# A change to a kernel

A Trainium2 kernel in raw Bass for eight cores. Each change is traced through the code before it is run; then its result is given, and at the end why.

## The inputs

The reference program's inputs, by name, type and shape, before any split over the cores:

~~~text
x: float32 [32, 64, 256]
ctx_2048: float32 [32, 64, 256]
itok_BxS_0_1023: int32 [32, 64]
g_xattn: float32 [4]
g_ffn: float32 [4]
L0_xattn_ln_w: float32 [256]
L0_xattn_ln_b: float32 [256]
L0_xattn_wq: float32 [2048, 256]
L0_xattn_wq_scale: float32 []
L0_xattn_q_in_scale: float32 [256]
L0_xattn_wqx: float32 [2048, 256]
L0_xattn_wqx_scale: float32 []
L0_xattn_qx_in_scale: float32 [256]
L0_xattn_wk: float32 [1024, 256]
L0_xattn_wk_scale: float32 []
L0_xattn_k_in_scale: float32 [256]
L0_xattn_wv: float32 [1024, 256]
L0_xattn_wv_scale: float32 []
L0_xattn_v_in_scale: float32 [256]
L0_xattn_w_kv_x: float32 [2048, 256]
L0_xattn_qln_w: float32 [128]
L0_xattn_qln_b: float32 [128]
L0_xattn_kln_w: float32 [128]
L0_xattn_kln_b: float32 [128]
L0_xattn_qxln_w: float32 [128]
L0_xattn_qxln_b: float32 [128]
L0_xattn_kxln_w: float32 [128]
L0_xattn_kxln_b: float32 [128]
L0_xattn_wproj: float32 [256, 4096]
L0_xattn_proj_w_scale: float32 []
L0_xattn_proj_in_scale: float32 []
L0_xattn_proj_smooth: float32 [4096]
L0_ffn_gate_w: float32 [32, 256]
L0_ffn_wg: float32 [32, 256, 176]
L0_ffn_wu: float32 [32, 256, 176]
L0_ffn_wd: float32 [32, 176, 256]
L0_ffn_swg: float32 [256, 352]
L0_ffn_swu: float32 [256, 352]
L0_ffn_swd: float32 [352, 256]
L1_xattn_q_w: float32 [256, 256]
L1_xattn_q_b: float32 [256]
L1_xattn_k_w: float32 [256, 256]
L1_xattn_k_b: float32 [256]
L1_xattn_v_w: float32 [256, 256]
L1_xattn_v_b: float32 [256]
L1_xattn_k_img_w: float32 [256, 256]
L1_xattn_k_img_b: float32 [256]
L1_xattn_v_img_w: float32 [256, 256]
L1_xattn_v_img_b: float32 [256]
L1_xattn_o_w: float32 [256, 256]
L1_xattn_o_b: float32 [256]
L1_xattn_norm_q_w: float32 [256]
L1_xattn_norm_k_w: float32 [256]
L1_xattn_norm_k_img_w: float32 [256]
L1_ffn_W_up: float32 [1024, 256]
L1_ffn_W_gate: float32 [1024, 256]
L1_ffn_W_down: float32 [256, 1024]
L2_xattn_Wq: float32 [256, 256]
L2_xattn_bq: float32 [256]
L2_xattn_Wkv: float32 [256, 512]
L2_xattn_bkv: float32 [512]
L2_xattn_Wp: float32 [256, 256]
L2_xattn_bp: float32 [256]
L2_ffn_gate_w: float32 [1024, 256]
L2_ffn_gate_b: float32 [1024]
L2_ffn_val_w: float32 [1024, 256]
L2_ffn_val_b: float32 [1024]
L2_ffn_out_w: float32 [256, 1024]
L2_ffn_out_b: float32 [256]
L3_xattn_W_kvc: float32 [256, 64]
L3_xattn_W_dq: float32 [256, 96]
L3_xattn_W_uq: float32 [96, 2048]
L3_xattn_W_qr: float32 [96, 1024]
L3_xattn_W_uk: float32 [64, 2048]
L3_xattn_W_kr: float32 [64, 64]
L3_xattn_W_uv: float32 [64, 2048]
L3_xattn_W_o: float32 [2048, 256]
L3_ffn_w_gate: float32 [1024, 256]
L3_ffn_w_up: float32 [1024, 256]
L3_ffn_w_down: float32 [256, 1024]
~~~

## The kernel

This version passes the check below. Parts that the changes do not touch are left out, as marked.

~~~python
import numpy as np
from contextlib import ExitStack
import concourse.bass as bass
from concourse import mybir
# ... lines 5 to 10 stand in the diff
AX = mybir.AxisListType
P = 128
CORES = 8
B_ALL, S, D = 32, 64, 256
B = B_ALL // CORES
T = B * S
NT = T // P
T_KEYS = B_ALL * S
NT_KEYS = T_KEYS // P
KD = D // P
BPT = P // S
DEPTH = 2
LN_EPS = 1e-5
ROUND = 1.5 * 2.0 ** 23
class Stage:
    used = []
    def __init__(self, nc, name):
# ... lines 28 to 33 left out
    def sb(self, name, shape, dt=F32):
        return self.ctx.enter_context(self.nc.sbuf_tensor(f"{self.name}_{name}", shape, dt))
    def ps(self, name, shape, dt=F32):
        return self.ctx.enter_context(self.nc.psum_tensor(f"{self.name}_{name}", shape, dt))
    def sem(self, name):
        s = self.sem_ctx.enter_context(self.nc.semaphore(f"{self.name}_{name}"))
        self.sems.append(s)
        return s
# ... lines 42 to 51 left out
class Steps:
    def __init__(self, eng, sem, first=0):
        self.eng, self.sem, self.first, self.count = eng, sem, first, 0
    def __call__(self, ins):
        self.count += 1
        ins.then_inc(self.sem, 1)
        self.eng.wait_ge(self.sem, self.first + self.count)
def tile_cols(n, size=P):
    return slice(n * size, (n + 1) * size)
SMALL = (("ln_w", KD), ("ln_b", KD), ("s_in", 4 * KD), ("w_s", 4), ("smooth", 32), ("proj", 2), ("head_ln", 8), ("gates", 8), ("l1x_gain", 2 * KD))
def small_columns(name):
    names = [n for n, _ in SMALL]
    first = sum(width for _, width in SMALL[:names.index(name)])
    return slice(first, first + SMALL[names.index(name)][1])
# ... lines 66 to 73 left out
ROPE = 64
def rope_table():
    half = ROPE // 2
# ... lines 77 to 81 left out
def fp8_round(nc, link, y, yb, step, out):
    link(nc.vector.tensor_scalar(yb, y, FP8_MAX, -FP8_MAX, ALU.min, ALU.max))
    link(nc.vector.tensor_scalar(step.bitcast(U16), yb.bitcast(U16), 0x7F80, None, ALU.bitwise_and))
    link(nc.vector.tensor_scalar(step, step, 2.0 ** -6, ROUND * 2.0 ** -3, ALU.max, ALU.mult))
# ... lines 86 to 114 left out
def in_turn(steps, order, units):
    furthest, nearest = (f(ahead for _, ahead, *_ in order) for f in (max, min))
    for m in range(-furthest, units - nearest):
        for name, ahead, *part in order:
            if 0 <= m + ahead < units:
                steps[name](m + ahead, *part)
L0_TENSOR_ORDER = (("turn_normal", 1), ("project", 2, 1), ("turn_probs", 0), ("score", 1), ("mix", 0), ("out", -1), ("project", 3, 0))
L0_SCALAR_ORDER = (("turned", 1), ("copy_probs", 0), ("normals", 2, 0), ("exp", 1), ("normals", 2, 1), ("scale_out", 0))
L0_VECTOR_ORDER = (("count", 2, 0), ("quantise", -1), ("shifts", 2, 0), ("count", 2, 1), ("soft", 1), ("shifts", 2, 1), ("norm_probs", 1))
def l0_xattn(nc, a, env):
    HD = P
    NG, BLOCKS = a["l0_w"].shape[0], a["l0_w"].shape[3]
    HP = (BLOCKS - 4) // 2
    SCALE = float(1.0 / np.sqrt(HD))
    X, HT, CT, ident = env.X, env.HT, env.CT, env.ident
    NORMS = HP + 1
    UNITS = NG * NT
# ... lines 132 to 134 left out
    with ExitStack() as hold:
        sb = lambda name, shape, dt=F32: hold.enter_context(nc.sbuf_tensor(f"l0x_{name}", shape, dt))
# ... lines 137 to 147 left out
        with Stage(nc, "l0x") as st:
            first, second = RowNorm(st, "first"), RowNorm(st, "second")
# ... lines 150 to 159 left out
            stats, mv, var, rstd, shift = st.sb("stats", [P, 6, 6]), st.sb("mv", [P, 6, 2]), st.sb("var", [P, 6]), st.sb("rstd", [P, 6]), st.sb("shift", [P, 6])
# ... lines 161 to 163 left out
            top, total, tinv = (st.sb(s, [P, 2 * BPT]) for s in ("top", "total", "tinv"))
            y, cat = st.sb("y", [P, 2 * HP, P]), st.sb("cat", [P, DEPTH, 2 * HP, P])
            yb, pow2 = (st.sb(s, [P, 2 * HP, P], BF16) for s in ("yb", "pow2"))
            ps = st.ps("ps", [P, 8, 512])
            ps_ab = ps[:, 0:2, :].rearrange("p a (j c) -> p a j c", c=P)
            ps_n = ps[:, 2:4, :].rearrange("p b c -> p (b c)").rearrange("p (j c) -> p j c", c=P)
            ps_s = ps[:, 4, 0:2 * BPT * S].rearrange("p (a b t) -> p a b t", a=2, b=BPT)
            ps_p = ps[:, 5, 0:2 * P].rearrange("p (a c) -> p a c", a=2)
            ps_o = ps[:, 5:5 + BPT, 2 * P:2 * P + 2 * HP * S].rearrange("p b (c s) -> p b c s", s=S)
            ps_y = ps[:, 7, :].rearrange("p (n d) -> p n d", d=D)
            ps_h = ps[:, 7, :].rearrange("p (k n t) -> p k n t", k=KD, n=NT)
            names = ("ab_made", "counted", "aggregated", "prob_step", "var_made", "rstd_made", "shift_made", "normal_made", "n_turned", "qk_copied",
                     "scores_made", "soft_step", "exp_made", "probs_made", "p_turned", "p_copied", "o_made", "o_scaled", "y_step", "cat_made", "y_made", "added")
            sems = {s: st.sem(s) for s in names}
            g = lambda s: sems[s]
            of = lambda att: slice(att * NORMS, (att + 1) * NORMS)
            tile = lambda m: slice(m % NT * P, (m % NT + 1) * P)
            with st.block() as block:
                @block.sync
                def _(sp):
# ... lines 184 to 190 left out
                    sp.dma_start(CT[:, :, T:T_KEYS], ctxT[:, :, T:T_KEYS]).then_inc(rest_loaded, 16)
# ... lines 192 to 196 left out
                def _(pool):
# ... lines 198 to 206 left out
                    first.power(nc, env, pool)
                    second.power(nc, env, pool)
                    for m in range(UNITS):
# ... lines 210 to 213 left out
                def _(pe):
# ... lines 215 to 240 left out
                    def score(m):
                        pe.wait_ge(g("qk_copied"), m + 1)
                        pe.wait_ge(g("soft_step"), 2 * m)
                        for att in range(2):
                            for b in range(BPT):
                                ins = mm(ps_s[:, att, b, :], qT[:, att, b].rearrange("p h s -> p (h s)"), kT[:, att, b * S:(b + 1) * S], start=True, stop=True)
# ... lines 247 to 253 left out
                    def mix(m):
# ... lines 255 to 259 left out
                        ins.then_inc(g("o_made"), 1)
# ... lines 261 to 275 left out
                def _(act):
                    def normals(m, att):
                        act.wait_ge(g("shift_made"), 2 * m + att + 1)
# ... lines 279 to 283 left out
                        if att == 0 and m >= VALUES:
                            act.wait_ge(g("o_made"), m - VALUES + 1)
                        ins = nc.scalar.copy(value[:, m % VALUES, att, :], ps_ab[:, att, HP + 1, :])
                        ins.then_inc(g("normal_made"), 1)
                    def turned(m):
                        act.wait_ge(g("n_turned"), m + 1)
                        act.wait_ge(g("scores_made"), m)
                        for att in range(2):
                            w = ln[:, 2 * att, :]
                            nc.scalar.activation(qT[:, att], ps_n[:, 3 * att:3 * att + HP, :].rearrange("p h (b s) -> p b h s", b=BPT), ACT.Identity,
                                                 scale=w[:, 0:1], bias=w[:, 1:2])
# ... lines 295 to 297 left out
                    def exp(m):
                        act.wait_ge(g("soft_step"), 2 * m + 2)
                        nc.scalar.activation(scores[:], scores[:], ACT.Exp, scale=SCALE).then_inc(g("exp_made"), 1)
# ... lines 301 to 303 left out
                    def scale_out(m):
                        act.wait_ge(g("o_made"), m + 1)
                        act.wait_ge(g("cat_made"), m)
                        for c in range(2 * HP):
                            ins = nc.scalar.activation(y[:, c, :].rearrange("p (b s) -> p b s", s=S), ps_o[:, :, c, :], ACT.Copy,
                                                       scale=inv_smooth[:, c // HP, m // NT, c % HP:c % HP + 1])
# ... lines 310 to 320 left out
                    for k in range(KD):
                        nc.scalar.activation(HT[:, k, :], ps_h[:, k].rearrange("p n t -> p (n t)"), ACT.Identity,
                                             scale=ln_w[:, k:k + 1], bias=ln_b[:, k:k + 1]).then_inc(HT_made, 1)
                    act.wait_ge(HT_made, KD)
                    act.wait_ge(scales_made, 1)
                    def scale_in(j):
                        for k in range(KD):
                            nc.scalar.activation(x_in[:, j, k, :], HT[:, k, :], ACT.Copy, scale=inv[:, j, k:k + 1]).then_inc(x_scaled, 1)
                    scale_in(0)
                    for j in range(len(LIN)):
# ... lines 331 to 333 left out
                        for k in range(KD):
                            nc.scalar.activation(xs[:, j, k, :], x_in[:, j, k, :], ACT.Copy, scale=s_out[:, j, k:k + 1]).then_inc(xs_made, 1)
                    in_turn({"normals": normals, "turned": turned, "exp": exp, "copy_probs": copy_probs, "scale_out": scale_out}, L0_SCALAR_ORDER, UNITS)
                @block.vector
                def _(dve):
# ... lines 339 to 349 left out
                    def shifts(m, att):
# ... lines 351 to 353 left out
                        nc.vector.scalar_tensor_tensor(out=shift[:, of(att)], in0=mv[:, of(att), 0], scalar=-1.0, in1=rstd[:, of(att)],
                                                       op0=ALU.mult, op1=ALU.mult).then_inc(g("shift_made"), 1)
# ... lines 356 to 361 left out
                    def norm_probs(m):
                        dve.wait_ge(g("exp_made"), m + 1)
# ... lines 364 to 368 left out
                        tt(flat(probs[:]), flat(scores[:]), tinv[:].unsqueeze(2).to_broadcast([P, 2 * BPT, S]), ALU.mult).then_inc(g("probs_made"), 1)
                    def quantise(m):
                        dve.wait_ge(g("o_scaled"), m + 1)
                        link = Steps(dve, g("y_step"), FP8_LINKS * m)
                        fl = lambda v: v.rearrange("p c t -> p (c t)")
                        if m >= DEPTH:
                            dve.wait_ge(g("y_made"), m - DEPTH + 1)
                        fp8_round(nc, link, fl(y[:]), fl(yb[:]), fl(pow2[:]), fl(cat[:, m % DEPTH])).then_inc(g("cat_made"), 1)
# ... lines 377 to 379 left out
                    for n in range(NT):
                        first.apply(nc, dve, h[:, n, :], X, n).then_inc(h_made, 1)
# ... lines 382 to 391 left out
                    nc.vector.tensor_tensor(s_out[:], s_in.rearrange("p (j k) -> p j k", k=KD), w_s.unsqueeze(2).to_broadcast([P, len(LIN), KD]), ALU.mult).then_inc(scales_made, 1)
# ... lines 393 to 398 left out
                    dve.wait_ge(g("y_made"), UNITS)
# ... lines 400 to 423 left out
    link(nc.vector.scalar_tensor_tensor(out=x, in0=work, scalar=c, in1=x, op0=ALU.mult, op1=ALU.add))
    link(nc.vector.scalar_tensor_tensor(out=out, in0=work, scalar=-c, in1=x, op0=ALU.mult, op1=ALU.add))
# ... lines 426 to 435 left out
SUM_PIECES = 8
# ... lines 437 to 447 left out
class Ahead:
    def __init__(self, nc, a, env, sb):
        self.nc, self.a, self.env = nc, a, env
        self.w_v, self.w_k, self.k_bias, self.v_bias = sb("w_v", [P, KD, D]), sb("w_k", [P, KD, D]), sb("k_bias", [P, D]), sb("v_bias", [P, KD])
        self.stage = sb("stage", [P, 4, T_KEYS])
        self.rounded, self.mx = sb("rounded", [P, T_KEYS], BF16), sb("mx", [P, MX_WIDE], BF16)
# ... lines 454 to 459 left out
        self.sums, self.inv = sb("w_sums", [P, SUM_PIECES, 6]), sb("w_inv", [P, 6])
# ... lines 461 to 463 left out
        self.sem = {name: env.sem(f"ahead_{name}") for name in names}
    def banks(self, st):
        self.ps, self.ps_t = st.ps("ps_ahead", [P, DEPTH, V_CHUNK]), st.ps("ps_turn", [P, 8, P], BF16)
# ... lines 467 to 471 left out
    def load(self, sp):
        a, g, env = self.a, self.sem, self.env
        H = a["l1f_downT"].shape[0]
        for j, w in enumerate(("up", "gate")):
            sp.dma_start(env.l1f_up[:, :, j * H:(j + 1) * H], a[f"l1f_{w}T"].rearrange("(k p) h -> p k h", p=P)).then_inc(g["l1f_loaded"], 16)
# ... lines 477 to 488 left out
    def sync(self, sp, b):
# ... lines 490 to 493 left out
        for j, at in enumerate(L2F_LOADS_AT):
            if b == at:
                if j < 2:
                    sp.wait_ge(g["v_rounded"], 2 * (j + 1))
                else:
                    sp.wait_ge(g["whole"], 8)
# ... lines 500 to 533 left out
    TOTALS = ((0, 3), (3, 5), (5, 6))
    def total(self, pe, i):
        first, last = self.TOTALS[i]
        pe.wait_ge(self.sem["summed"], 2 * last)
# ... lines 538 to 566 left out
        for o, first in enumerate(ROUND_VALUES_AT):
# ... lines 568 to 571 left out
    def copy_values(self, act, ps, i):
        o, c = divmod(i, T_KEYS // V_CHUNK)
        act.wait_ge(self.sem["v_made"], i + 1)
        self.nc.scalar.activation(self.stage[:, o, c * V_CHUNK:(c + 1) * V_CHUNK], ps[:, i % DEPTH, :], ACT.Identity,
                                  bias=self.v_bias[:, o:o + 1]).then_inc(self.sem["v_copied"], 1)
    def half_values(self, o, half):
        return self.stage[:, o, half * MX_WIDE:(half + 1) * MX_WIDE]
    def shift_values(self, act, o, half):
# ... lines 580 to 583 left out
        self.nc.scalar.activation(v, v, ACT.Identity, scale=self.v_inv[:, o:o + 1], bias=self.shifts[:, 0:1]).then_inc(self.sem["v_shifted"], 1)
    def whole_values(self, act, o, half):
# ... lines 586 to 588 left out
        self.nc.scalar.activation(self.rounded[:, half * MX_WIDE:(half + 1) * MX_WIDE], self.half_values(o, half), ACT.Identity,
                                  bias=self.shifts[:, 1:2]).then_inc(self.sem["v_rounded"], 1)
    def ternary(self, i):
        env, j = self.env, i
        H = env.l1f_up.shape[2] // 2
# ... lines 594 to 599 left out
    def round_ternary(self, act, j, step, half):
# ... lines 601 to 604 left out
        if step == 0:
            act.wait_ge(g["scaled"], 1 + (j >= 3) + (j == 5))
            self.nc.scalar.activation(w, w, ACT.Copy, scale=self.inv[:, j:j + 1]).then_inc(g[f"ternary{j}"], 1)
        elif step == 1:
            act.wait_ge(g["cleared"], 3)
            act.wait_ge(g[f"ternary{j}"], half + 1)
            self.nc.scalar.activation(w, w, ACT.Identity, bias=self.shifts[:, 0:1]).then_inc(g[f"ternary{j}"], 1)
        else:
            act.wait_ge(g[f"ternary{j}"], half + 3)
            self.nc.scalar.activation(out, w, ACT.Sign, bias=self.shifts[:, 1:2]).then_inc(g["whole"], 1)
    def magnitude(self, act, j, step):
# ... lines 616 to 618 left out
        each, width = SUM_PIECES // w.shape[1], w.shape[1] * w.shape[2] // SUM_PIECES
        act.wait_ge(g["summed"], 2 * j + step)
# ... lines 621 to 623 left out
        ins.then_inc(g["summed"], 1)
    def copy(self, act, kind, i):
        env = self.env
# ... lines 627 to 640 left out
        for o, first in enumerate(ROUND_VALUES_AT):
# ... lines 642 to 651 left out
    def scale(self, dve, i):
        g, env = self.sem, self.env
        first, last = self.TOTALS[i]
# ... lines 655 to 658 left out
        add, floor = (1e-8, 0.0) if i == 0 else (0.0, 1e-5)
        link = Steps(dve, g["gamma_step"], 2 * i)
        link(self.nc.vector.tensor_scalar(gamma, self.ps[:, 1, 0:last - first], 1.0 / count, add, ALU.mult, ALU.add))
        link(self.nc.vector.tensor_scalar(gamma, gamma, floor, None, ALU.max))
        self.nc.vector.reciprocal(self.inv[:, first:last], gamma).then_inc(g["scaled"], 1)
    def round_values(self, dve, o, part):
        g, ts = self.sem, self.nc.vector.tensor_scalar
        s, i = self.env.v_scale[:, o:o + 1], self.v_inv[:, o:o + 1]
        link = Steps(dve, g["v_step"], 5 * o + min(part, 2))
        if part < 2:
            dve.wait_ge(g["v_copied"], (o + 1) * T_KEYS // V_CHUNK)
# ... lines 670 to 674 left out
        else:
            dve.wait_ge(g["v_shifted"], 2 * (o + 1))
            v = self.stage[:, o, :]
            ts(v, v, ROUND + 127.0, ROUND - 127.0, ALU.min, ALU.max).then_inc(g["v_clipped"], 1)
    K_LINKS = (3, 3, 3, 2)
    def round_keys(self, dve, u, part):
        g, nc = self.sem, self.nc
        tt, ts = nc.vector.tensor_tensor, nc.vector.tensor_scalar
        link = Steps(dve, g["k_step"], sum(self.K_LINKS) * u + sum(self.K_LINKS[:part]))
# ... lines 684 to 687 left out
        if part == 0:
# ... lines 689 to 691 left out
            tt(self.keys[:], self.ps[:, 0, :].rearrange("p (n d) -> p n d", d=D), self.k_bias[:].unsqueeze(1).to_broadcast([P, NT, D]), ALU.add).then_inc(g["k_read"], 1)
# ... lines 693 to 719 left out
        link = Steps(dve, g["mx_step"], sum(self.MX_LINKS) * i + sum(self.MX_LINKS[:part]))
# ... lines 721 to 738 left out
def l0_ffn(nc, a, env):
    E = a["l0f_gateT"].shape[1]
    TOTAL = a["l0f_down"].shape[0]
    ROUTED = TOTAL - a["L0_ffn_swd"].shape[0]
    TOP = 6
    GROUP = 2
# ... lines 745 to 749 left out
    PARTS, SLOT = 3, E
    rows = [min(P, TOTAL - b * P) for b in range(NB)]
    X, HT, ident, identb = env.X, env.HT, env.ident, env.identb
    with ExitStack() as hold:
        sb = lambda name, shape, dt=F32: hold.enter_context(nc.sbuf_tensor(f"l0f_{name}", shape, dt))
# ... lines 755 to 758 left out
        def load_weights(sp, i):
            first, last = i * GROUP * P, min((i + 1) * GROUP * P, TOTAL)
            sp.dma_start(up[:, i % RING, :, 0:last - first], a["l0f_up"][:, :, first:last]).then_inc(loaded[i % RING], 16)
            full = (last - first) // P
            if full:
                sp.dma_start(down[:, i % RING, 0:full, :], a["l0f_down"][first:first + full * P, :].rearrange("(r p) d -> p r d", p=P)).then_inc(loaded[i % RING], 16)
            if first + full * P < last:
                sp.dma_start(down[0:last - first - full * P, i % RING, full, :], a["l0f_down"][first + full * P:last, :]).then_inc(loaded[i % RING], 16)
# ... lines 767 to 769 left out
        with Stage(nc, "l0f_route") as st:
# ... lines 771 to 776 left out
            top, total, inv, more = (st.sb(s, [P, NT]) for s in ("top", "total", "inv", "more"))
# ... lines 778 to 780 left out
            gate_loaded, h_made, x_turned, x_copied, l_made, step, exp_made, found, one_made, parts_made, turned, copied = (st.sem(s) for s in names)
            wide = lambda v: v.unsqueeze(2).to_broadcast([P, NT, E])
            with st.block() as block:
# ... lines 784 to 818 left out
                def _(act):
# ... lines 820 to 826 left out
                    nc.scalar.activation(p[:], p[:], ACT.Exp).then_inc(exp_made, 1)
# ... lines 828 to 833 left out
                def _(dve):
# ... lines 835 to 841 left out
                    dve.wait_ge(exp_made, 1)
# ... lines 843 to 867 left out
            half, hid = (st.sb(s, [P, DEPTH, T]) for s in ("half", "hid"))
# ... lines 869 to 937 left out
def l1_xattn(nc, a, env):
    NH = 16
    HD = D // NH
# ... lines 941 to 943 left out
    X, ident, CT = env.X, env.ident, env.CT
    c_twice = env.c_twice = env.ctx.enter_context(nc.sbuf_tensor("c_twice", [P, KD, NT * BPT, 2, S], F32))
    with Stage(nc, "l1x") as st:
        wT = st.sb("wT", [P, 4, KD, D])
        row_norm = RowNorm(st, "norm")
        bias = st.sb("bias", [P, 4, D])
# ... lines 950 to 959 left out
        top, total, inv = (st.sb(s, [P, NT, NH]) for s in ("top", "total", "inv"))
        probsT, o, oT, y = st.sb("probsT", [P, NT, NH // 2, P]), st.sb("o", [P, NT, D]), st.sb("oT", [P, NT, KD, P]), st.sb("y", [P, NT, D])
        ps_first, ps_t, ps_o = st.ps("ps_first", [P, 2, 512]), st.ps("ps_t", [P, 2 * KD, P]), st.ps("ps_o", [P, NT, D])
        ps_s, ps_second = st.ps("ps_s", [P, NH, S]), st.ps("ps_second", [P, 2, 512])
# ... lines 964 to 974 left out
        Q, K, V, O = range(4)
        with st.block() as block:
            @block.sync
            def _(sp):
                for j, w, loaded in ((K, "k_img", "k_loaded"), (Q, "q", "q_loaded"), (V, "v_img", "v_loaded")):
                    sp.dma_start(wT[:, j], a[f"l1x_{w}T"].rearrange("(k p) o -> p k o", p=P)).then_inc(g(loaded), 16)
                for j, w in ((Q, "q"), (K, "k_img"), (V, "v_img"), (O, "o")):
                    sp.dma_start(bias[:, j, :], a[f"L1_xattn_{w}_b"].partition_broadcast(P)).then_inc(g("bias_loaded"), 16)
                sp.dma_start(wT[:, O], a["l1x_oT"].rearrange("(k p) o -> p k o", p=P)).then_inc(g("o_loaded"), 16)
            @block.gpsimd
            def _(pool):
# ... lines 986 to 991 left out
                nc.gpsimd.affine_select(out=head_mask[:], in_=head_mask[:], compare_op=ALU.is_ge, fill=0.0, base=0,
                                        pattern=[[-HD, HH]], channel_multiplier=1).then_inc(g("masked"), 1)
                pool.wait_ge(g("masked"), 3)
                nc.gpsimd.affine_select(out=head_mask[:], in_=head_mask[:], compare_op=ALU.is_ge, fill=0.0, base=HD - 1,
                                        pattern=[[HD, HH]], channel_multiplier=-1).then_inc(g("masked"), 1)
                row_norm.power(nc, env, pool)
                for k in range(KD):
                    nc.gpsimd.tensor_copy(c_twice[:, k], CT[:, k, 0:NT * P].rearrange("p (b s) -> p b s", s=S).unsqueeze(2).to_broadcast([P, NT * BPT, 2, S])).then_inc(g("c_copied"), 1)
# ... lines 1000 to 1003 left out
            def _(pe):
# ... lines 1005 to 1037 left out
                def mix(n):
# ... lines 1039 to 1046 left out
                    ins.then_inc(g("o_made"), 1)
# ... lines 1048 to 1091 left out
            def _(act):
# ... lines 1093 to 1098 left out
                def exp(n):
                    act.wait_ge(g("soft_step"), 2 * n + 2)
                    nc.scalar.activation(scores[:, n], scores[:, n], ACT.Exp, scale=float(SCALE)).then_inc(g("exp_made"), 1)
# ... lines 1102 to 1104 left out
                def copy_mix(n):
                    act.wait_ge(g("o_made"), n + 1)
                    nc.scalar.copy(o[:, n, :], ps_o[:, n, :]).then_inc(g("o_copied"), 1)
# ... lines 1108 to 1125 left out
            def _(dve):
# ... lines 1127 to 1135 left out
                def spread_values(n):
                    dve.wait_ge(g("v_made"), n + 1)
                    tt(values[:, n], ps_v[n], bias[:, 2:3, :].to_broadcast([P, BPT, D]), ALU.add).then_inc(g("value_step"), 1)
# ... lines 1139 to 1143 left out
                def scale(n):
# ... lines 1145 to 1160 left out
                def norm_probs(n):
                    link = Steps(dve, g("norm_step"), 2 * n)
                    dve.wait_ge(g("exp_made"), n + 1)
# ... lines 1164 to 1166 left out
                def add(n):
                    dve.wait_ge(g("y_made"), n + 1)
                    tt(y[:, n, :], ps_y[n], bias[:, 3, :], ALU.add).then_inc(g("y_read"), 1)
# ... lines 1170 to 1200 left out
def l2_ffn(nc, a, env):
    H = a["l2f_outT"].shape[0]
    HK = H // P
    X, identb = env.X, env.identb
    upT, downT, gamma = env.l2f_up, env.l2f_down, env.l2f_gamma
    with Stage(nc, "l2f") as st:
# ... lines 1207 to 1212 left out
        bias = st.sb("bias", [P, 2 * H])
# ... lines 1214 to 1227 left out
        with st.block() as block:
# ... lines 1229 to 1232 left out
            def _(sp):
                sp.dma_start(bias[:, 0:H], a["L2_ffn_gate_b"].partition_broadcast(P)).then_inc(bias_loaded, 16)
                sp.dma_start(bias[:, H:2 * H], a["L2_ffn_val_b"].partition_broadcast(P)).then_inc(bias_loaded, 16)
                sp.dma_start(out_bias[:], a["L2_ffn_out_b"].partition_broadcast(P)).then_inc(bias_loaded, 16)
            @block.vector
            def _(dve):
                row_norm.count(nc, dve, X)
                def round_x(n, p):
                    link = Steps(dve, x_step, n * X_LINKS)
# ... lines 1242 to 1245 left out
                def round_inter(n, p):
                    link = Steps(dve, i_step, n * I_LINKS)
                    link(nc.vector.tensor_scalar(scales[:, n, 0:2], gamma[:, 0:2], x_stat[:, p, 1:2], None, ALU.mult))
                    dve.wait_ge(gate_summed, n + 1)
                    nc.vector.scalar_tensor_tensor(out=gate[:], in0=ps_gate[:], scalar=scales[:, n, 0:1], in1=bias[:, 0:H],
                                                   op0=ALU.mult, op1=ALU.add).then_inc(gate_made, 1)
                    dve.wait_ge(val_summed, n + 1)
                    nc.vector.scalar_tensor_tensor(out=val[:], in0=ps_val[:], scalar=scales[:, n, 1:2], in1=bias[:, H:2 * H],
# ... lines 1254 to 1334 left out
class LowRank:
    LOADS = 7
    def __init__(self, nc, a, env):
        self.nc, self.a = nc, a
        self.ctx = env.ctx.enter_context(ExitStack())
        sb = lambda name, shape, dt=F32: self.ctx.enter_context(nc.sbuf_tensor(f"l3x_{name}", shape, dt))
        self.QC, self.KVC, self.HD, self.NH = a["L3_xattn_W_dq"].shape[1], a["L3_xattn_W_kvc"].shape[1], 128, a["l3x_uq"].shape[1]
# ... lines 1342 to 1345 left out
        raw = lambda name, width: self.ctx.enter_context(nc.sbuf_tensor(f"l3x_{name}", [self.HD, self.NH, width], F32))
# ... lines 1347 to 1370 left out
    def copy(self, act, ps, heads):
        for h in heads:
            slot, half = h % self.PLACES, slice(h % 2 * self.KVC, (h % 2 + 1) * self.KVC)
# ... lines 1374 to 1378 left out
def l1_ffn(nc, a, env):
    H = a["l1f_downT"].shape[0]
    HK = H // P
    X, ident = env.X, env.ident
    upT, downT, gamma = env.l1f_up, env.l1f_down, env.l1f_gamma
    low = env.low_rank = LowRank(nc, a, env)
    with Stage(nc, "l1f") as st:
# ... lines 1386 to 1394 left out
        with st.block() as block:
# ... lines 1396 to 1402 left out
            def _(pe):
# ... lines 1404 to 1414 left out
                for b in range(HK):
                    for first, ps, read, done in ((0, ps_up, silu_made, up_made), (H, ps_gate, hidden_made, gate_made)):
                        if b >= DEPTH:
                            pe.wait_ge(read, b - DEPTH + 1)
                        for k in range(KD):
                            ins = nc.tensor.matmul(ps[:, b % DEPTH, 0:T], upT[:, k, first + b * P:first + (b + 1) * P], xT[:, k, :], start=(k == 0), stop=(k == KD - 1))
# ... lines 1421 to 1425 left out
            def _(act):
                act.wait_ge(x_turned, 1)
                nc.scalar.copy(xT[:].rearrange("p k (n t) -> p n k t", t=P), ps_x[:]).then_inc(x_copied, 1)
                for b in range(HK):
# ... lines 1430 to 1432 left out
                    nc.scalar.activation(act_up[:, b % DEPTH, :], ps_up[:, b % DEPTH, 0:T], ACT.Silu, scale=gamma[:, 0:1]).then_inc(silu_made, 1)
            @block.vector
            def _(dve):
                row_norm.count(nc, dve, X)
                for n in range(NT):
                    row_norm.apply(nc, dve, xh[:, n, :], X, n).then_inc(xh_made, 1)
                nc.vector.tensor_tensor(out_scale[:], gamma[:, 2:3], env.gates[:, 5:6], ALU.mult).then_inc(scale_made, 1)
                for b in range(HK):
                    dve.wait_ge(silu_made, b + 1)
                    dve.wait_ge(gate_made, b + 1)
                    if b >= DEPTH:
                        dve.wait_ge(down_made, b - DEPTH + 1)
                    nc.vector.scalar_tensor_tensor(out=hidden[:, b % DEPTH, :], in0=ps_gate[:, b % DEPTH, 0:T], scalar=gamma[:, 1:2], in1=act_up[:, b % DEPTH, :],
                                                   op0=ALU.mult, op1=ALU.mult).then_inc(hidden_made, 1)
                dve.wait_ge(scale_made, 1)
                dve.wait_ge(down_made, HK)
# ... lines 1449 to 1455 stand in the diff
    for m in range(units):
        at = m * (T_KEYS // L2_BANK) % L2_BANKS
        long_first = at == L2_BANKS - 2
        widths = (2, 1, 1) if long_first else (1, 2, 1)
        firsts = (0, 2, 3) if long_first else (2, 0, 3)
        for k, (width, first) in enumerate(zip(widths, firsts)):
            banks = [(at + b) % L2_BANKS for b in range(width)]
            assert banks == list(range(banks[0], banks[0] + width))
            all_pieces.append((first * L2_BANK, width * L2_BANK, banks[0], max(last[b] for b in banks)))
            for b in banks:
                last[b] = L2_PIECES * m + k + 1
            at += width
    return all_pieces
def l2_xattn(nc, a, env):
    NH, HD, PARTS = L2_HEADS, L2_HEAD, L2_PARTS
    ROWS = PARTS * HD
    QSCALE = float(1.0 / np.sqrt(HD))
    X, ident, identb = env.X, env.ident, env.identb
    with ExitStack() as hold:
        sb = lambda name, shape, dt=F32: hold.enter_context(nc.sbuf_tensor(f"l2x_{name}", shape, dt))
        PAIR, BASE = 2, L2_BASE
        NB2 = NH // PAIR
        QT, KT, V, v_scale = sb("QT", [P, NB2, T], BF16), env.KT, env.V, env.v_scale
        q_scale, minus_q_scale = sb("q_scale", [P, NT, NH]), sb("minus_q_scale", [P, NT, NH])
        w_p = sb("w_p", [P, KD, D])
        p_bias = sb("p_bias", [P, D])
        with Stage(nc, "l2x_queries") as st:
            norm = RowNorm(st, "norm")
            w_q, bias = st.sb("w_q", [P, KD, D]), st.sb("bias", [P, D])
            xh, xT = st.sb("xh", [P, NT, D]), st.sb("xT", [P, KD, T])
            qk, scale, inv = st.sb("qk", [P, NT, D]), st.sb("scale", [P, NT, NH]), st.sb("inv", [P, NT, NH])
            parts_wide = st.sb("parts", [P, NT, NH, BASE], BF16)
            parts = parts_wide[:, :, :, 0:ROWS].rearrange("p n h (a d) -> p (n h) a d", d=HD)
# ... lines 1489 to 1494 left out
            with st.block() as block:
                @block.sync
                def _(sp):
                    sp.dma_start(w_q[:], a["L2_xattn_Wq"].rearrange("(k p) o -> p k o", p=P)).then_inc(loaded, 16)
                    sp.dma_start(bias[:], a["L2_xattn_bq"].partition_broadcast(P)).then_inc(loaded, 16)
# ... lines 1500 to 1537 left out
                def _(dve):
                    tt, ts = nc.vector.tensor_tensor, nc.vector.tensor_scalar
                    link = Steps(dve, step)
                    heads = qk[:].rearrange("p n (h d) -> p (n h) d", d=HD)
                    flat = lambda v: v[:].rearrange("p n h -> p (n h)")
                    wide = lambda v: flat(v).unsqueeze(2).to_broadcast([P, NT * NH, HD])
# ... lines 1544 to 1547 left out
                    link(tt(qk[:], ps_q[:], bias[:].unsqueeze(1).to_broadcast([P, NT, D]), ALU.add))
                    link(ts(qk[:], qk[:], QSCALE, None, ALU.mult))
                    link(nc.vector.tensor_reduce(flat(scale), heads, AX.X, ALU.max, apply_absolute_value=True))
                    link(ts(scale[:], scale[:], 1.0 / 127.0, LEAST, ALU.mult, ALU.max))
                    link(nc.vector.reciprocal(inv[:], scale[:]))
                    link(tt(heads, heads, wide(inv), ALU.mult))
                    link(ts(qk[:], qk[:], ROUND, -ROUND, ALU.add, ALU.add))
                    link(ts(qk[:], qk[:], 127.0, -127.0, ALU.min, ALU.max))
                    link(nc.vector.tensor_copy(q_scale[:], scale[:]))
                    link(ts(minus_q_scale[:], scale[:], -1.0, None, ALU.mult))
                    dve.wait_ge(cleared, 1)
                    for part in range(PARTS):
                        link(nc.vector.tensor_copy(parts[:, :, part, :], heads))
                    dve.sem_inc(parts_made, 1)
        out = sb("out", [P, NT, D])
        with Stage(nc, "l2x") as st:
            WIDE, TURNS_OUT = T_KEYS // 2, L2_LAG + 1
            HT8 = NT_KEYS // 2
# ... lines 1566 to 1577 stand in the diff
            read_by = lambda m, j: L2_PIECES * (m + 1) if j else L2_PIECES * m + (1 if pieces[L2_PIECES * m][1] == WIDE else 2)
            larger_found = st.sem("larger_found")
            with st.block() as block:
                @block.sync
                def _(sp):
                    for m in range(UNITS):
                        p = m % TURNS_OUT
# ... lines 1585 to 1603 stand in the diff
                        h, n = divmod(m, NT)
                        rows = slice(h % PAIR * BASE, (h % PAIR + 1) * BASE)
                        first, width, bank, free_after = pieces[L2_PIECES * m + k]
                        if free_after > 0:
                            pe.wait_ge(exp_made, free_after)
                        for c in range(0, width, L2_BANK):
                            ins = nc.tensor.matmul(bank_of(bank, width)[:, c:c + L2_BANK], QT[rows, h // PAIR, n * P:(n + 1) * P],
                                                   KT[rows, h // PAIR, first + c:first + c + L2_BANK], start=True, stop=True)
                        ins.then_inc(s_made, 1)
                    def mix(m):
# ... lines 1614 to 1639 stand in the diff
                def _(dve):
                    def find(m, k):
# ... lines 1642 to 1668 stand in the diff
            turned, scaled, y_made, y_read, added = (st.sem(s) for s in ("turned", "scaled", "y_made", "y_read", "added"))
            with st.block() as block:
                @block.tensor
                def _(pe):
                    for k in range(KD):
                        for n in range(NT):
                            ins = nc.tensor.transpose(ps_t[:, k, n * P:(n + 1) * P], out[:, n, k * P:(k + 1) * P], ident[:])
                    ins.then_inc(turned, 1)
                    pe.wait_ge(scaled, KD)
                    for n in range(NT):
                        for k in range(KD):
                            ins = nc.tensor.matmul(ps_y[:, n, :], oT[:, k, n * P:(n + 1) * P], w_p[:, k, :], start=(k == 0), stop=(k == KD - 1))
                    ins.then_inc(y_made, 1)
                @block.scalar
                def _(act):
                    act.wait_ge(turned, 1)
                    for k in range(KD):
                        nc.scalar.activation(oT[:, k, :], ps_t[:, k, :], ACT.Copy, scale=v_scale[:, k:k + 1]).then_inc(scaled, 1)
                @block.vector
                def _(dve):
                    dve.wait_ge(y_made, 1)
                    nc.vector.tensor_tensor(y[:], ps_y[:], p_bias[:].unsqueeze(1).to_broadcast([P, NT, D]), ALU.add).then_inc(y_read, 1)
                    dve.wait_ge(y_read, 1)
                    nc.vector.scalar_tensor_tensor(out=X[:], in0=y[:], scalar=env.gates[:, 2:3], in1=X[:], op0=ALU.mult, op1=ALU.add).then_inc(added, 1)
def l3_xattn(nc, a, env):
    low = env.low_rank
    QC, KVC, HD, NH, LR, HALF, q_up, v_out = low.QC, low.KVC, low.HD, low.NH, low.LR, ROPE // 2, low.q_up, low.v_out
    LOOKBACK = 8
    SCALE = float(1.0 / np.sqrt(HD + ROPE).astype(np.float32))
    BIG = 1e30
    X, ident, CT = env.X, env.ident, env.CT
    with Stage(nc, "l3x") as st:
# ... lines 1701 to 1717 left out
        top, total, inv = (st.sb(s, [P, NT, NH]) for s in ("top", "total", "inv"))
        probsT, oT = st.sb("probsT", [P, NT, NH // 2, P]), st.sb("oT", [P, NT, NH // 2, P])
        ps = st.ps("ps", [P, 8, 512])
        two_banks = lambda bank, width: ps[:, bank:bank + 2, :].rearrange("p b c -> p (b c)").rearrange("p (h c) -> p h c", c=width)
        q_bank = lambda n, half: 2 if n > 0 or half > 0 else 0
        ps_s, ps_T = two_banks(0, S), two_banks(4, P)
# ... lines 1724 to 1728 left out
        names = ("indexed", "masked", "converted", "xh_made", "x_turned", "x_copied", "low_made", "low_copied",
                 "key_step", "key_made", "key_turned", "keys_copied", "values_made", "values_spread", "q_made", "rope_step",
                 "q_copied", "q_roped", "q_turned", "qT_copied", "mask_step", "masks_made", "scores_made", "s_read", "soft_step", "norm_step", "exp_made",
                 "probs_made", "p_turned", "p_copied", "o_made", "o_copied", "y_made", "added")
        sems = {s: st.sem(s) for s in names}
        g = lambda s: sems[s]
        wide_heads = lambda v, heads=NH: v.unsqueeze(1).to_broadcast([P, heads, v.shape[1]])
        wide_keys = lambda v: v.unsqueeze(2).to_broadcast([P, NH, S])
        heads_of = lambda half: slice(half * NH // 2, (half + 1) * NH // 2)
        with st.block() as block:
# ... lines 1739 to 1749 left out
            def _(pe):
                mm = nc.tensor.matmul
                def project_queries(n, half):
# ... lines 1753 to 1755 left out
                    bank, width = q_bank(n, half), NH // 2 * LR
                    for c in range(2):
                        ins = mm(ps[:, bank + c, :], qcT[:, tile_cols(n)], q_up[:].rearrange("c h r -> c (h r)")[:, half * width + c * 512:half * width + (c + 1) * 512],
# ... lines 1759 to 1768 left out
                def score(n):
                    if n > 0:
                        pe.wait_ge(g("s_read"), n)
                    for half in range(2):
                        pe.wait_ge(g("qT_copied"), 2 * n + half + 1)
                        for h in range(half * NH // 2, (half + 1) * NH // 2):
                            for b in range(BPT):
                                ins = mm(ps_s[b * S:(b + 1) * S, h, :], qT[:, n, h, b * S:(b + 1) * S], keysT[:, n * P + b * S:n * P + (b + 1) * S], start=True, stop=True)
# ... lines 1777 to 1786 left out
                def mix(n):
                    pe.wait_ge(g("p_copied"), n + 1)
                    for bank in range(2):
                        pairs_of = slice(bank * NH // 4, (bank + 1) * NH // 4)
# ... lines 1791 to 1793 left out
                        ins.then_inc(g("o_made"), 1)
# ... lines 1795 to 1844 left out
            def _(act):
# ... lines 1846 to 1851 left out
                def exp(n):
                    act.wait_ge(g("soft_step"), 3 * n + 3)
                    nc.scalar.activation(scores[n], scores[n], ACT.Exp).then_inc(g("exp_made"), 1)
# ... lines 1855 to 1857 left out
                def copy_mix(n):
                    for bank in range(2):
                        act.wait_ge(g("o_made"), 2 * n + bank + 1)
                        pairs_of = slice(bank * NH // 4, (bank + 1) * NH // 4)
# ... lines 1862 to 1884 left out
            def _(dve):
# ... lines 1886 to 1895 left out
                link = Steps(dve, g("mask_step"))
# ... lines 1897 to 1936 left out
                def soft(n):
# ... lines 1938 to 1940 left out
                    tt(scores[n], ps_s, wide_heads(scaled_good[:, n, :]), ALU.mult).then_inc(g("s_read"), 1)
# ... lines 1942 to 1945 left out
                def norm_probs(n):
                    dve.wait_ge(g("exp_made"), n + 1)
# ... lines 1948 to 1968 left out
def l3_ffn(nc, a, env):
    H = a["L3_ffn_w_gate"].shape[0]
    HK = H // P
    X, identb = env.X, env.identb
# ... lines 1973 to 2075 left out
class Env:
    def __init__(self, nc, a, ctx):
        sb = lambda name, shape, dt=F32: ctx.enter_context(nc.sbuf_tensor(name, shape, dt))
        self.sem = lambda name: ctx.enter_context(nc.semaphore(name))
        self.stored = self.sem("stored")
        self.X = sb("X", [P, NT, D])
# ... lines 2082 to 2092 left out
        sb = lambda name, shape, dt=F32: self.ctx.enter_context(nc.sbuf_tensor(name, shape, dt))
# ... lines 2094 to 2102 left out
        self.V, self.v_scale = sb("V", [P, NT_KEYS, D], BF16), sb("v_scale", [P, KD])
# ... lines 2104 to 2109 left out
        env = Env(nc, a, ctx)
# ... lines 2111 to 2165 left out
~~~

## The check

Each version is built for the chip and then run in the instruction-level simulator with its race detector on. The run must end, and the outputs must be finite and agree with the reference within bounds. A version can fail by a data race, a semaphore race, a deadlock, NaN or inf, wrong values, a read of memory that it has not written, or a refusal by the build. The simulator fills memory that was never written with NaN and refuses most reads of bytes that still belong to an earlier tile.

## Change 1, to the kernel above

~~~diff
--- before.py
+++ after.py
@@ -5,6 +5,7 @@
 F32 = mybir.dt.float32
 BF16 = mybir.dt.bfloat16
 I32 = mybir.dt.int32
+I16 = mybir.dt.int16
 U16 = mybir.dt.uint16
 ALU = mybir.AluOpType
 ACT = mybir.ActivationFunctionType
@@ -1449,7 +1450,8 @@
                 nc.vector.scalar_tensor_tensor(out=X[:], in0=ps_y[:, :, 0:D], scalar=out_scale[:], in1=X[:], op0=ALU.mult, op1=ALU.add).then_inc(added, 1)
 L2_LAG = 2
 L2_TENSOR_ORDER = (("score", 1, 2), ("score", 2, 0), ("score", 2, 1), ("mix", -L2_LAG))
-L2_VECTOR_ORDER = (("find", 1, 2), ("quantise", 0, 0), ("quantise", 0, 1), ("find", 2, 0), ("find", 2, 1), ("finish", -L2_LAG))
+L2_VECTOR_ORDER = (("find", 1, 2), ("largest", 1), ("widen", 0, 0), ("widen", 0, 1), ("find", 2, 0), ("find", 2, 1), ("finish", -L2_LAG))
+L2_GROUP, L2_WHOLE_DEPTH = 4, 3
 L2_BANKS, L2_BANK, L2_PIECES = 7, 512, 3
 def score_pieces(units):
     last, all_pieces = [0] * L2_BANKS, []
@@ -1566,12 +1568,13 @@
             UNITS = NH * NT
             pieces = score_pieces(UNITS)
             LN255 = float(np.log(255.0))
-            e, r, rT = env.l1f_up, st.sb("r", [P, TURNS_OUT, T_KEYS], BF16), st.sb("rT", [P, TURNS_OUT, NT_KEYS, P], BF16)
+            whole = env.l1f_up[:].rearrange("p a b -> p (a b)").bitcast(I16).rearrange("p (d t) -> p d t", t=T_KEYS)
+            r, rT = st.sb("r", [P, TURNS_OUT, T_KEYS], BF16), st.sb("rT", [P, TURNS_OUT, NT_KEYS, P], BF16)
             top, larger, shift = st.sb("top", [P, DEPTH, L2_PIECES]), st.sb("larger", [P, DEPTH]), st.sb("shift", [P, DEPTH])
-            sums, total = st.sb("sums", [P, DEPTH, NT, L2_PIECES]), st.sb("total", [P, NT])
-            ps_s, ps_o = st.ps("ps_s", [P, L2_BANKS * L2_BANK]), st.ps("ps_o", [P, NT, 2 * HD])
-            names = ("s_made", "topped", "shift_made", "exp_made", "rounded", "o_made", "summed", "out_made")
-            s_made, topped, shift_made, exp_made, rounded, o_made, summed, out_made = (st.sem(s) for s in names)
+            sums, total, ln255 = st.sb("sums", [P, DEPTH, NT, L2_GROUP, L2_PIECES]), st.sb("total", [P, NT, L2_GROUP]), st.sb("ln255", [P, 1])
+            ps_s, ps_o = st.ps("ps_s", [P, L2_BANKS * L2_BANK]), st.ps("ps_o", [P, DEPTH, NT, L2_GROUP * HD])
+            names = ("constant_made", "s_made", "topped", "shift_made", "exp_made", "widened", "o_made", "summed", "out_made")
+            constant_made, s_made, topped, shift_made, exp_made, widened, o_made, summed, out_made = (st.sem(s) for s in names)
             turned = [[st.sem(f"turned{p}{j}") for j in range(2)] for p in range(TURNS_OUT)]
             half = lambda j: slice(j * WIDE, (j + 1) * WIDE)
             bank_of = lambda bank, width: ps_s[:, bank * L2_BANK:bank * L2_BANK + width]
@@ -1585,19 +1588,11 @@
                         if m >= TURNS_OUT:
                             sp.wait_ge(o_made, m - TURNS_OUT + 1)
                         for j in range(2):
-                            sp.wait_ge(rounded, 2 * m + j + 1)
+                            sp.wait_ge(widened, 2 * m + j + 1)
                             sp.dma_start_transpose(rT[:, p, j * HT8:(j + 1) * HT8, :], r[:, p, half(j)]).then_inc(turned[p][j], 16)
                 @block.gpsimd
                 def _(pool):
-                    for m in range(UNITS):
-                        h, n = divmod(m, NT)
-                        p = slice(m % DEPTH, m % DEPTH + 1)
-                        pool.wait_ge(topped, L2_PIECES * (m + 1))
-                        nc.gpsimd.tensor_scalar(larger[:, p], top[:, m % DEPTH, 0:1], top[:, m % DEPTH, 1:2], top[:, m % DEPTH, 2:3], ALU.max, ALU.max).then_inc(larger_found, 1)
-                        if m >= DEPTH:
-                            pool.wait_ge(exp_made, L2_PIECES * (m - DEPTH + 1))
-                        pool.wait_ge(larger_found, m + 1)
-                        nc.gpsimd.tensor_scalar(shift[:, p], larger[:, p], minus_q_scale[:, n, h:h + 1], LN255, ALU.mult, ALU.add).then_inc(shift_made, 1)
+                    nc.gpsimd.memset(ln255[:], LN255).then_inc(constant_made, 1)
                 @block.tensor
                 def _(pe):
                     def score(m, k):
@@ -1614,26 +1609,37 @@
                         h, n = divmod(m, NT)
                         for j in range(2):
                             pe.wait_ge(turned[m % TURNS_OUT][j], 16 * (m // TURNS_OUT + 1))
-                        if n == 0:
-                            pe.wait_ge(out_made, h)
+                        group, of_group = divmod(h, L2_GROUP)
+                        if n == 0 and of_group == 0 and group >= DEPTH:
+                            pe.wait_ge(out_made, group - DEPTH + 1)
                         for t in range(NT_KEYS):
-                            ins = nc.tensor.matmul(ps_o[:, n, 0:HD], rT[:, m % TURNS_OUT, t, :], V[:, t, h * HD:(h + 1) * HD], start=(t == 0), stop=(t == NT_KEYS - 1))
+                            ins = nc.tensor.matmul(ps_o[:, group % DEPTH, n, of_group * HD:(of_group + 1) * HD], rT[:, m % TURNS_OUT, t, :], V[:, t, h * HD:(h + 1) * HD], start=(t == 0), stop=(t == NT_KEYS - 1))
                         ins.then_inc(o_made, 1)
                     in_turn({"score": score, "mix": mix}, L2_TENSOR_ORDER, UNITS)
                 @block.scalar
                 def _(act):
                     def exp(m, k):
                         h, n = divmod(m, NT)
+                        group, of_group = divmod(h, L2_GROUP)
                         first, width, bank, _ = pieces[L2_PIECES * m + k]
                         if k == 0:
-                            if m >= DEPTH:
-                                act.wait_ge(rounded, 2 * (m - DEPTH + 1))
+                            if m >= L2_WHOLE_DEPTH:
+                                act.wait_ge(widened, 2 * (m - L2_WHOLE_DEPTH + 1))
                             act.wait_ge(shift_made, m + 1)
-                            if n == 0 and h >= DEPTH:
-                                act.wait_ge(summed, 3 * (h - DEPTH + 1))
-                        nc.scalar.activation(e[:, m % DEPTH, first:first + width], bank_of(bank, width), ACT.Exp, scale=q_scale[:, n, h:h + 1],
-                                             bias=shift[:, m % DEPTH:m % DEPTH + 1], accum_out=sums[:, h % DEPTH, n, k:k + 1]).then_inc(exp_made, 1)
+                            if n == 0 and of_group == 0 and group >= DEPTH:
+                                act.wait_ge(summed, 3 * (group - DEPTH + 1))
+                        nc.scalar.activation(whole[:, m % L2_WHOLE_DEPTH, first:first + width], bank_of(bank, width), ACT.Exp, scale=q_scale[:, n, h:h + 1],
+                                             bias=shift[:, m % DEPTH:m % DEPTH + 1], accum_out=sums[:, group % DEPTH, n, of_group, k:k + 1]).then_inc(exp_made, 1)
+                    def move(m):
+                        h, n = divmod(m, NT)
+                        p = slice(m % DEPTH, m % DEPTH + 1)
+                        if m >= DEPTH:
+                            act.wait_ge(exp_made, L2_PIECES * (m - DEPTH + 1))
+                        act.wait_ge(larger_found, m + 1)
+                        nc.scalar.activation(shift[:, p], larger[:, p], ACT.Identity, scale=minus_q_scale[:, n, h:h + 1], bias=ln255[:, 0:1]).then_inc(shift_made, 1)
+                    act.wait_ge(constant_made, 1)
                     for m in range(UNITS):
+                        move(m)
                         for k in range(L2_PIECES):
                             exp(m, k)
                 @block.vector
@@ -1642,27 +1648,35 @@
                         _, width, bank, _ = pieces[L2_PIECES * m + k]
                         dve.wait_ge(s_made, L2_PIECES * m + k + 1)
                         if m >= DEPTH and k == 0:
+                            dve.wait_ge(larger_found, m - DEPTH + 1)
+                        nc.vector.tensor_reduce(top[:, m % DEPTH, k:k + 1], bank_of(bank, width), AX.X, ALU.max).then_inc(topped, 1)
+                    def largest(m):
+                        p = slice(m % DEPTH, m % DEPTH + 1)
+                        dve.wait_ge(topped, L2_PIECES * (m + 1))
+                        if m >= DEPTH:
                             dve.wait_ge(shift_made, m - DEPTH + 1)
-                        nc.vector.tensor_reduce(top[:, m % DEPTH, k:k + 1], bank_of(bank, width), AX.X, ALU.max).then_inc(topped, 1)
-                    def quantise(m, j):
+                        nc.vector.tensor_reduce(larger[:, p], top[:, m % DEPTH, :], AX.X, ALU.max).then_inc(larger_found, 1)
+                    def widen(m, j):
                         dve.wait_ge(exp_made, read_by(m, j))
                         if m >= TURNS_OUT:
                             dve.wait_ge(turned[m % TURNS_OUT][j], 16 * (m // TURNS_OUT))
-                        nc.vector.tensor_scalar(r[:, m % TURNS_OUT, half(j)], e[:, m % DEPTH, half(j)], ROUND, -ROUND, ALU.add, ALU.add).then_inc(rounded, 1)
+                        nc.vector.tensor_copy(r[:, m % TURNS_OUT, half(j)], whole[:, m % L2_WHOLE_DEPTH, half(j)]).then_inc(widened, 1)
                     def finish(m):
-                        h, n = divmod(m, NT)
-                        if n < NT - 1:
+                        group, of_group = divmod(m, NT * L2_GROUP)
+                        if of_group < NT * L2_GROUP - 1:
                             return
-                        link = Steps(dve, summed, 3 * h)
-                        if h > 0:
-                            dve.wait_ge(out_made, h)
-                        link(nc.vector.tensor_reduce(total[:], sums[:, h % DEPTH], AX.X, ALU.add))
+                        link = Steps(dve, summed, 3 * group)
+                        if group > 0:
+                            dve.wait_ge(out_made, group)
+                        link(nc.vector.tensor_reduce(total[:], sums[:, group % DEPTH], AX.X, ALU.add))
                         link(nc.vector.reciprocal(total[:], total[:]))
                         link(nc.vector.tensor_scalar(total[:], total[:], LEAST, None, ALU.max))
-                        dve.wait_ge(o_made, (h + 1) * NT)
-                        nc.vector.tensor_tensor(out[:, :, h * HD:(h + 1) * HD], ps_o[:, :, 0:HD], total[:].unsqueeze(2).to_broadcast([P, NT, HD]),
-                                                ALU.mult).then_inc(out_made, 1)
-                    in_turn({"find": find, "quantise": quantise, "finish": finish}, L2_VECTOR_ORDER, UNITS)
+                        dve.wait_ge(o_made, m + 1)
+                        cols = slice(group * L2_GROUP * HD, (group + 1) * L2_GROUP * HD)
+                        by_head = lambda v: v.rearrange("p n (h d) -> p n h d", d=HD)
+                        nc.vector.tensor_tensor(by_head(out[:, :, cols]), by_head(ps_o[:, group % DEPTH]),
+                                                total[:].unsqueeze(3).to_broadcast([P, NT, L2_GROUP, HD]), ALU.mult).then_inc(out_made, 1)
+                    in_turn({"find": find, "largest": largest, "widen": widen, "finish": finish}, L2_VECTOR_ORDER, UNITS)
         with Stage(nc, "l2x_out") as st:
             oT, y = st.sb("oT", [P, KD, T]), st.sb("y", [P, NT, D])
             ps_t, ps_y = st.ps("ps_t", [P, KD, T]), st.ps("ps_y", [P, NT, D])
~~~

### Trace

1. The diff in order.
   - I16 is added.
   - The vector order gains `largest` at +1, and `quantise` becomes `widen`. `L2_GROUP, L2_WHOLE_DEPTH = 4, 3` are new.
   - `whole` is an int16 view of `env.l1f_up`. `sums` and `total` are sized by group, and `ln255` is new; `ps_o` is `[P, DEPTH, NT, L2_GROUP * HD]`; `constant_made` and `widened` are new semaphores.
   - Sync waits on `widened`. The GpSimd loop becomes one memset.
   - `mix` waits on `out_made` only per group and writes a group slot.
   - `exp` writes `whole` three deep. ScalarE gains `move`, which makes `shift`.
   - VectorE: `find` waits on `larger_found`; `largest`, `widen` and the grouped `finish` are new.

2. `whole`. The old `e[:, m % DEPTH, first:first + width]` reached column 2047 of each of KD = 2 rows, so `l1f_up` holds at least 4096 elements per partition. Taken as fp32, that is 16384 B, or four int16 rows of 2048. Three rows need 12288 B. Unit 0 takes row 0, unit 3 takes row 0 again. `exp(3, 0)` waits `widened >= 2`, which is both halves of unit 0; `exp(m, 0)` in general waits for both halves of m-3. `widen(m, j)` waits `exp_made >= read_by(m, j)`. Reuse and first read are both ordered. Values lie at or below about 255, within int16, and 0..255 is exact in bf16.

3. Does `shift` still get the same value, and in time? Old: `larger * minus_q_scale + LN255`. New: Identity with scale `minus_q_scale[:, n, h:h + 1]` and bias `ln255[:, 0:1]`. The Trainium skill page on ScalarE gives `func(scale * in + bias)`, so the value agrees. `ln255` is written by the memset and `act.wait_ge(constant_made, 1)` precedes every `move`. `move(m)` waits `larger_found >= m + 1`; its slot was last read by `exp(m - 2, *)`, covered by `exp_made >= 3(m - 1)`. `exp(m, 0)` waits `shift_made >= m + 1`. Closed.

4. `top` and `larger`, two slots each. `largest(0)` waits `topped >= 3`, all three columns. `find(2, 0)` waits `larger_found >= 1`, so unit 0's `top` is read; pieces 1 and 2 follow that wait. `largest(2)` waits `shift_made >= 1`, so `move(0)` has read the slot. `larger_found` now has one incrementing engine. ScalarE starts exp only after `largest`, so no `find` still reads those score banks.

5. Can the queues block each other? DVE trip i runs find(i+1,2), largest(i+1), widen(i,0..1), find(i+2,0..1), finish(i-2). PE's score(i+1,2) at its last bank needs the exp of unit i's first bank, which needs `larger_found >= i + 1` from trip i-1 and `widened >= 2(i - 2)` from trip i-3. `largest(i+1)` needs `move(i-1)`, behind exp of unit i-2 and `largest(i-1)`. `widen(i)` needs the transpose of unit i-3, issued after widen(i-3). Every need points to an earlier trip, so no cycle appears.

6. Group bookkeeping. NT = 4, so a group is 16 units. `finish` acts at m = 15, 31, and so on, with `summed` base 0, 3, 6. `exp(32, 0)` waits `summed >= 3`, after group 0's sums are reduced. `sums` reduces `[P, 4, 4, 3]` to `[P, 4, 4]`, the shape of `total`. `widen(17, 1)` in the same trip as `finish(15)` has waited `exp_made >= 54`, more than the 48 that group 0 needs. At the tail, `finish(UNITS - 1)` comes after `widen(UNITS - 1, 1)`. Each `link` is waited for. The output columns run `group * 4 * HD` for 4 * HD columns, matching the head order.

7. `ps_o` in bytes. `ps_s` takes 7 * 512 fp32, which is seven banks. The line defining L2_HEAD is not printed. `PAIR` of 2 with P = 128 points to BASE 64, and a separate `ROWS = PARTS * HD` inside `BASE` points to HD = 16 with 16 heads. Then `ps_o` is 2 * 4 * 64 * 4 = 2048 B: one bank, the eighth. With HD = 32 it would be 4096 B and not fit at all. Under HD = 16 space is exactly enough, and both group slots lie in the same bank.

8. Accumulation in that bank. `mix` runs its 16 matmuls for one head and tile to the end before another `start=True`. The Trainium skill page on PSUM says such a start clears bits and not data, so finished heads and the other slot keep their sums. Closed.

9. What orders VectorE's read of slot 0 against TensorE's writes to slot 1? Old: `if n == 0: pe.wait_ge(out_made, h)` stopped the next head until the read was done. New: `if n == 0 and of_group == 0 and group >= DEPTH`. For unit 16, h = 4, group = 1, so there is no wait. `finish(15)` waits `o_made >= 16` and reads `ps_o[:, 0]`. `mix(16)` waits only on `turned[16 % TURNS_OUT]` for its two halves and writes `ps_o[:, 1]`.

10. Does another chain close it? `finish(15)` is at DVE trip 17. PE then runs score(19,2), score(20,0), score(20,1) and `mix(16)`. The scores need exp through unit 18 at most, hence `larger_found >= 19` (largest(18), trip 17, ahead of finish) and `widened >= 32` (widen(15), trip 15). The transposes of unit 16 need widen(16), trip 16. All lie before `finish(15)` on VectorE; none wait for `out_made`. So `mix(16)` may write the bank while `finish(15)` reads it, on all 128 partitions. The bytes differ, but the Trainium skill page on PSUM makes any TensorE write against a VectorE read in one bank and quadrant a collision, disjoint columns included. The same opens at units 32 and 48.

11. Remaining operands. VectorE's `finish` has one PSUM tensor input and three free dimensions, with `total` broadcast on the last. GpSimd touches only SBUF. `widen` casts int16 to bf16 in SBUF. Nothing further opens. Rounding of the int16 output is not stated for ScalarE; a half-unit difference would be small in any case.

12. Weighing. The values, slots and queue order hold. The unordered pair of step 10 exists at each of the first group boundaries, while its detection depends on bank granularity and the inferred HD = 16. The forecast is a PSUM bank conflict between `mix` of a new group and `finish` of the previous one, with a pass the main alternative if only byte overlap is judged.

Verdict before the run: it fails with a data race (chance of passing: 42 in 100).

### Result

The version failed with a data race.

~~~text
PsumBankConflict: PSUM bank conflict (core 0): PE WRITE(l2x_ps_o) and the earlier DVE READ(l2x_ps_o) both use PSUM bank 7, partitions 0-31, and nothing orders them: the earlier instruction is DVE instruction #921 and engine PE is only synchronized with DVE instructions through #913.
Prior Instruction I-6445 : DVE TensorTensor wait:S[l2x_o_made]>=8 out=[dt.float32@l2x_out_set:[[512, 128], [256, 2], [1, 64]]] in=[dt.float32@l2x_ps_o_set:[[256, 128], [1, 128]], dt.float32@l2x_total_set:[[8, 128], [1, 8], [0, 16]]] op=AluOpType.mult  update:S[l2x_out_made]++1
Current Instruction I-5448 :  PE Matmult wait:S[l2x_turned21]>=48 out=[dt.float32@l2x_ps_o_set+128:[[256, 128], [1, 16]]] in=[dt.bfloat16@V_set+64:[[4096, 128], [1, 16]], dt.bfloat16@l2x_rT_set+4096:[[6144, 128], [1, 128]]] start_tensor_calc=True stop_tensor_calc=False tile_size=(128, 128) tile_position=(0, 0) 
~~~

## Trying a fix

Steps 9 and 10 found this fault, with unit 8 replacing unit 16 because NT is 2: DVE #921, `l2x_o_made` at 8, is `finish(7)`; the PE write at +128, `turned21` at 48, is `mix(8)`. Only bank 7 remains beside `ps_s`, so the repair must order the engines.

~~~diff
--- before.py
+++ after.py
@@ -1611,6 +1611,6 @@
                             pe.wait_ge(turned[m % TURNS_OUT][j], 16 * (m // TURNS_OUT + 1))
                         group, of_group = divmod(h, L2_GROUP)
-                        if n == 0 and of_group == 0 and group >= DEPTH:
-                            pe.wait_ge(out_made, group - DEPTH + 1)
+                        if n == 0 and of_group == 0 and group > 0:
+                            pe.wait_ge(out_made, group)
                         for t in range(NT_KEYS):
                             ins = nc.tensor.matmul(ps_o[:, group % DEPTH, n, of_group * HD:(of_group + 1) * HD], rT[:, m % TURNS_OUT, t, :], V[:, t, h * HD:(h + 1) * HD], start=(t == 0), stop=(t == NT_KEYS - 1))
~~~

Every later group's first write now waits for the previous group's read, and `finish` already waits for every earlier write. `mix(8)` needs `finish(7)` of vector trip 9, which needs tensor work only through trip 9, so no cycle appears. No space is added. The hidden risk is how ScalarE rounds into int16, which the stopped run may not have judged; the other slot waits hold on recount. Chance of passing: 88 in 100.

The patched version passed the check.

The pass confirms that the new wait closes the conflict without a deadlock, and that the int16 values stay within bounds in the simulator; the patched version was not run on a chip. The patch cures the fault. It gives up the overlap of a new group's first `mix` with the previous group's `finish`, which the second `ps_o` slot was for. The wait per group, rather than per head, stays.

## Why change 1 failed

The deciding rule, in the message and on the Trainium skill page on PSUM, counts conflicts by bank and quadrant, not by byte. Before the change, `pe.wait_ge(out_made, h)` at each head kept the two engines apart. The skill page reports `PSUM_COLLISION`, with wrong data for colliding readers, when such accesses overlap in time, so results on a chip could be wrong too.

The trace in hindsight. Steps 9 and 10 decided it, with the right two accesses and the right rule, though at the wrong units.

Step 6, "NT = 4, so a group is 16 units": T = 4 * 64 = 256, so NT = 2 and a group is 8 units. `finish` acts at 7, 15, 23 and 31, and `sums` reduces `[P, 2, 4, 3]` to `[P, 2, 4]`. The wait `summed >= 3` therefore falls at `exp(16, 0)`, not `exp(32, 0)`, and the widen beside group 0's `finish(7)` is `widen(9, 1)`, which has waited `exp_made >= 30` against the 24 that the group needs.

Step 7, "2048 B": 2 * 2 * 64 * 4 = 1024 B, not "exactly enough". "With HD = 32 it would be 4096 B": 2048 B, which fits and is still one bank, so the conflict did not depend on HD = 16, as step 12 has it. HD = 16 was a guess; the message confirms it.

Steps 9 and 10 name unit 16 and `finish(15)` as the first pair: it is unit 8 and `finish(7)`. "Units 32 and 48": the later boundaries are 16 and 24 (D / HD gives 16 heads, so 32 units).

The patched version keeps the int16 path of step 11, and its values passed in the simulator.

To carry over. When a change double-buffers a PSUM tile inside one bank and relaxes the writer's wait to the slot distance, check which wait still orders TensorE's write to one slot against another engine's read or write of the other on the same quadrants, because conflicts count by bank and quadrant. Compute the tile count from the printed constants before naming units.
